# A change to a kernel

A Trainium2 kernel in raw Bass. Each change is traced through the code before it is run; then its result is given, and at the end why.

## The inputs

From the reference program:

~~~python
kernel_name = 'mk_prb_d1_jaxref_r4_b26716'
_drawn_inputs = setup_inputs
def setup_inputs(seed: int=0):
    np.random.seed(seed)
    _w = jnp.asarray
    def _L0_attn_setup():
        import jax, jax.numpy as jnp
        import numpy as np
        import math
        D_MODEL = 512
        NUM_HEADS = 16
        HEAD_DIM = D_MODEL // NUM_HEADS
        key = jax.random.key(seed)
        k_x, k_wqkv, k_bqkv, k_wo, k_bo = jax.random.split(key, 5)
        B, S = (2, 512)
        scale = 1.0 / math.sqrt(D_MODEL)
        return {'x': jax.random.normal(k_x, (B, S, D_MODEL), dtype=jnp.float32), 'w_qkv': jax.random.normal(k_wqkv, (3 * D_MODEL, D_MODEL), dtype=jnp.float32) * scale, 'b_qkv': jax.random.normal(k_bqkv, (3 * D_MODEL,), dtype=jnp.float32) * 0.01, 'w_out': jax.random.normal(k_wo, (D_MODEL, D_MODEL), dtype=jnp.float32) * scale, 'b_out': jax.random.normal(k_bo, (D_MODEL,), dtype=jnp.float32) * 0.01}
    _L0_attn_in = _L0_attn_setup()
    def _L0_ffn_setup():
        import jax, jax.numpy as jnp
        import numpy as np
        HIDDEN = 512
        INTER = 1408
        B, S = (2, 512)
        def _ternary(key, shape):
            return jax.random.randint(key, shape, -1, 2).astype(jnp.float32)
        key = jax.random.key(seed)
        ks = jax.random.split(key, 7)
        x = jax.random.normal(ks[0], (B, S, HIDDEN), dtype=jnp.float32)
        gate_w = _ternary(ks[1], (INTER, HIDDEN))
        up_w = _ternary(ks[2], (INTER, HIDDEN))
        down_w = _ternary(ks[3], (HIDDEN, INTER))
        gate_s = jax.random.uniform(ks[4], (INTER,), minval=0.01, maxval=0.1, dtype=jnp.float32)
        up_s = jax.random.uniform(ks[5], (INTER,), minval=0.01, maxval=0.1, dtype=jnp.float32)
        down_s = jax.random.uniform(ks[6], (HIDDEN,), minval=0.01, maxval=0.1, dtype=jnp.float32)
        return {'x': x, 'gate_w': gate_w, 'up_w': up_w, 'down_w': down_w, 'gate_s': gate_s, 'up_s': up_s, 'down_s': down_s}
    _L0_ffn_in = _L0_ffn_setup()
    _d = {'L0_attn_x': _L0_attn_in['x'], 'L0_attn_w_qkv': _L0_attn_in['w_qkv'], 'L0_attn_b_qkv': _L0_attn_in['b_qkv'], 'L0_attn_w_out': _L0_attn_in['w_out'], 'L0_attn_b_out': _L0_attn_in['b_out'], 'L0_ffn_gate_w': _L0_ffn_in['gate_w'], 'L0_ffn_up_w': _L0_ffn_in['up_w'], 'L0_ffn_down_w': _L0_ffn_in['down_w'], 'L0_ffn_gate_s': _L0_ffn_in['gate_s'], 'L0_ffn_up_s': _L0_ffn_in['up_s'], 'L0_ffn_down_s': _L0_ffn_in['down_s']}
    _x0 = _d['L0_attn_x']
    _d['L0_attn_x'] = jax.random.normal(jax.random.fold_in(jax.random.key(seed), 1), (16, 512, 512), dtype=_x0.dtype)
    del _x0
    return _d
def setup_inputs(seed=0):
    import zlib
    import numpy as np
    out = dict(_drawn_inputs(seed))
    spreads = {}
    factors = {'L0_attn_b_qkv': 8.0, 'L0_attn_b_out': 8.0}
    for name, (base, spread) in spreads.items():
        noise = np.random.default_rng([zlib.crc32(name.encode()), seed]).standard_normal(out[name].shape)
        drawn = base * np.exp(spread * noise) if base else spread * noise
        out[name] = jnp.asarray(drawn.astype(out[name].dtype))
    for name, factor in factors.items():
        out[name] = (out[name] * factor).astype(out[name].dtype)
    return out
~~~

## The kernel

This version passes the check below. Parts that the changes do not touch are left out, as marked.

~~~python
from contextlib import ExitStack
import math
import concourse.bass as bass
from concourse import mybir
F32 = mybir.dt.float32
F16 = mybir.dt.float16
I32 = mybir.dt.int32
ALU = mybir.AluOpType
ACT = mybir.ActivationFunctionType
AX = mybir.AxisListType.X
P = 128
B, S, D = 16, 512, 512
H, HD = 16, 32
FF = 1408
EPS = 1e-5
DC = D // P
TT = S // P
NT = FF // P
E3 = 3 * D
HG = P // HD
HC = HD + 2
OW = 2 * HC
HSHIFT = 2.0 ** -7
SUM_SHIFT = 2.0 ** -14
MASK = -2.0 ** 100
NOMAX = 2.0 ** 126
UNITS = [(kind, 2 * pair + e) for pair in range(2) for kind, e in
         (("U3", 0), ("U20", 0), ("U3", 1), ("U20", 1), ("U1", 0))]
NU = len(UNITS)
NCH = 2 * NU
CW = 1024
CB = CW // P
LAG_V = 2
FIRST_BY_DVE = 3
PE_PAD = 15
BUSY_NONE = 7
BUSY_SCALE = 13
BUSY_SCORES = {6: 5}
BUSY_VALUES = {(0, 5): 10}
def regions(unit):
    kind, g = UNITS[unit]
    if kind == "U3":
        return [(g, 3, 0)]
    if kind == "U20":
        return [(g, 0, 0), (g, 2, P)]
    return [(g, 1, 0), (g + 1, 1, 2 * P)]
def pieces(s):
    return [(jj, g, qt, jj * 512 + col) for jj in range(2) for g, qt, col in regions(s // 2)]
PIECES_UNTIL = [sum(len(pieces(i)) for i in range(s + 1)) for s in range(NCH)]
# ... lines 50 to 64 left out
PLANS = {"none": PLAN_NONE, "first": PLAN_FIRST, "mid": PLAN, "last": PLAN_LAST, "tail": PLAN_TAIL}
PARTS = dict(v=3, q=3, k=3, r=3, s=3, g=2, u=2, o=3, d=6, D=6)
TILE_ORDER = [0, 2, 3, 1]
def has(mode, kind):
    if kind in "obf":
        return mode != "first"
    if kind == "D":
        return mode == "tail"
    if kind in "rsyYxRnl":
        return mode in ("first", "mid")
    if kind in "hHtOPSwBC":
        return mode == "first"
# ... lines 77 to 79 left out
def o_rank(mode, t):
    return TILE_ORDER.index(t) if mode == "tail" else t
BEFORE = {"first": "none", "mid": "mid", "last": "mid", "tail": "last"}
def lay_out(mode):
    items, seen, placed, ends = [], {}, {}, {}
    for s, text in enumerate(PLANS[mode]):
# ... lines 86 to 90 left out
        for i, item in enumerate(parts):
# ... lines 92 to 95 left out
            placed.setdefault(place, []).append((items.index(item), seen[item]))
            seen[item] += 1
            if seen[item] == PARTS[item[0]]:
                ends.setdefault(place, []).append(items.index(item))
    assert all(seen[kind, i] == PARTS[kind] for kind, i in items)
    return items, placed, ends
MODES = ("none", "first", "mid", "last", "tail")
ITEMS, PLACED, ENDS = ({m: lay_out(m)[i] for m in MODES} for i in range(3))
assert len(ITEMS["mid"]) % 3 == 0
BASE = {"none": -len(ITEMS["first"]) - len(ITEMS["none"]), "first": -len(ITEMS["first"]), "mid": 0, "last": 0,
        "tail": len(ITEMS["last"])}
def bank_of(mode, n):
    return 5 + (BASE[mode] + n) % 3
def bank_at(mode, kind, i):
    return bank_of(mode, ITEMS[mode].index((kind, i)))
# ... lines 111 to 168 left out
TABLES = {
    "none": dict(DVE=DVE_NONE, ACT=ACT_NONE, POOL=POOL_NONE),
    "first": dict(DVE=DVE_FIRST, ACT=ACT_FIRST, POOL=POOL_FIRST), "mid": dict(DVE=DVE_MID, ACT=ACT_MID, POOL=POOL_MID),
    "last": dict(DVE=DVE_LAST, ACT=ACT_LAST, POOL=POOL_LAST), "tail": dict(DVE=DVE_TAIL, ACT=ACT_TAIL, POOL=POOL_TAIL),
# ... lines 173 to 176 left out
def read_places(engine, mode):
    places = {}
    for s, text in enumerate(TABLES[mode][engine]):
        parts = text.split("|")
        assert len(parts) == steps(engine, mode)
        for place, part in enumerate(parts):
            places[s, place] = [(w[0], int(w[1:])) for w in part.split() if mode == "none" or has(mode, w[0])]
    return places
READ_PLACES = {(e, m): read_places(e, m) for e in STEPS for m in ("none", "first", "mid", "last", "tail")}
V_COUNT = {2: 1, 3: 2, 0: 3, 1: 4}
PER = dict(
    qk_ready=2 * DC, qk_hi=2 * DC, qk_lo=2 * DC, v_ready=TT, v_hi=TT, v_lo=TT,
    s_ready=NU, s_max=PIECES_UNTIL[-1], exp_done=2 * NCH, p_hi=NCH, p_lo=NCH, pt0=16 * NCH, pt1=16 * NCH,
    pv_ready=NCH, o_sum=NCH, o_recip=NCH, o_norm=NCH, o_hi=NCH, o_lo=NCH, turned01=32, turned23=32,
    gate_ready=NT, up_ready=NT, tanh_done=NT, gated=NT, hidden=NT, h_hi=NT, h_lo=NT,
    down_ready=TT, ffn_scaled=TT, proj_ready=TT, out_added=TT, x_plus_bias=TT, x_plus_ffn=TT,
    res_loaded=16, out_stored=16 * TT, x_loaded=16, x_turned=16 * TT,
    ln_stats=TT, ln_moments=TT, ln_vareps=1, ln_rstd=1, ln_norm=TT, ln_hi=TT, ln_lo=TT,
)
def at(b, name, n):
    return b * PER[name] + n
QKV, GATE, UP, OUT, DOWN = range(5)
BLOCKS = [3 * DC, NT, NT, DC, NT]
WB = 512
# ... lines 201 to 211 left out
for n in range(0, DC, 2):
    lay_group(OUT, n, n + 1)
for n in range(0, NT, 2):
    lay_group(DOWN, *range(n, min(n + 2, NT)))
GROUPS_OF = [[n for n, g in enumerate(GROUPS) if g[0] == i] for i in range(5)]
OUTS_GROUPS = GROUPS_OF[OUT] + GROUPS_OF[DOWN]
MAX_COL = {QKV: 0, "hidden": 1, GATE: 2, UP: 3, OUT: 4, DOWN: 5, "bias": 6}
SMALLS = 3 * DC + 2 * NT
UNFLAGGED = 3
LO_W = 64
LO_CHUNKS = (0, 8)
POOL_GROUPS = (8, 12)
def pool_groups(until=len(GROUPS)):
    first, end = (6 + n for n in POOL_GROUPS)
    return max(0, min(end, until) - first)
def groups_until(*kinds):
    return max(max(GROUPS_OF[i]) for i in kinds) + 1
def ready_with(i, n):
    return max(k for k, (_, first, _) in enumerate(GROUPS) if first <= AT_BLOCK[i, n]) + 1
FFN_IN_MAX_ITEM = 8
def block_program(nc, x, w_qkv, gate, up, w_out, down, smalls, b_out, down_s, out):
    with ExitStack() as ctx:
        def sb(name, shape, dt=F32):
            return ctx.enter_context(nc.sbuf_tensor(name, shape, dt))
# ... lines 236 to 239 left out
        vv = sb("vv", [P, TT, H, OW], F16)
# ... lines 241 to 244 left out
        region_a = sb("region_a", [P, 2 * TT * D], F16)
        region_b = sb("region_b", [P, TT, D])
        ffn_out = sb("ffn_out", [P, TT, D])
        o_hl = sb("o_hl", [P, DC, TT, 2, P], F16)
# ... lines 249 to 252 left out
        bout_bc = sb("bout_bc", [P, D])
        downs_bc = sb("downs_bc", [P, D])
# ... lines 255 to 269 left out
        cst = sb("cst", [P, 8])
        lo_max = sb("lo_max", [LO_W, 2])
        lo_flag = sb("lo_flag", [P, 2])
        stats = sb("stats", [P, TT, 6])
        moments = sb("moments", [P, TT, 2])
        vareps = sb("vareps", [P, TT])
        minus_half = sb("minus_half", [P, TT])
        rstd = sb("rstd", [P, TT])
        ps = ctx.enter_context(nc.psum_tensor("ps", [P, 8, 512], F32))
        o_t = region_a[:, :].rearrange("p (c t w n) -> p c t w n", c=DC, t=TT, w=2)
        x_hl = region_a[:, :].rearrange("p (t w n) -> p t w n", w=2, t=TT)
        x_in = res = region_b
# ... lines 282 to 284 left out
        def h_t(w, f, toks=slice(0, S)):
# ... lines 286 to 292 left out
        turned_max = ps[0:2, 4, 0:P]
        spread_two = ps[:, 4, P:P + 2]
        summed_lo = ps[0:1, 4, 510:512]
        squared_lo = ps[0:LO_W, 4, 408:408 + LO_W]
        def weight(i, w, n, col, width):
            start = 2 * WB * AT_BLOCK[i, n] + WB * w + col
            return memory[:, start:start + width]
        def o_slot(i, n):
            return ps[:, 4, i * OW:i * OW + n]
        def o_halves(n):
            return ps[:, 4, 0:n * OW].rearrange("p (s two c) -> p s c two", two=2, c=HC)[:, :, 0:HD + 1, :]
        def o_sums(n):
            return ps[:, 4, 4 * OW:4 * OW + n * (HD + 1)].rearrange("p (s c) -> p s c", c=HD + 1)
        def o_dst(s, w):
            kind, g = UNITS[s // 2]
            cols = slice(2 * HD * (s % 2), 2 * HD * (s % 2) + 2 * HD)
            if kind == "U3":
                return o_hl[:, g, 2:3, w, cols].rearrange("p t (j d) -> p j t d", d=HD)
            if kind == "U20":
                return o_hl[:, g, 0:2, w, cols].rearrange("p t (j d) -> p j t d", d=HD)
            return o_hl[:, g:g + 2, 3, w, cols].rearrange("p e (j d) -> p j e d", d=HD)
# ... lines 314 to 316 left out
        sem = {n: ctx.enter_context(nc.semaphore(n)) for n in PER}
        weights_loaded = [ctx.enter_context(nc.semaphore(f"weights_loaded{i}")) for i in range(5)]
        qkv_loaded = [ctx.enter_context(nc.semaphore(f"qkv_loaded{k}")) for k in range(3)]
        first_loaded = [ctx.enter_context(nc.semaphore(f"first_loaded{t}")) for t in range(TT - 1)]
        smalls_loaded = ctx.enter_context(nc.semaphore("smalls_loaded"))
        gate_loaded_last = ctx.enter_context(nc.semaphore("gate_loaded_last"))
        up_loaded_last = ctx.enter_context(nc.semaphore("up_loaded_last"))
        qkv_max = ctx.enter_context(nc.semaphore("qkv_max"))
        ffn_in_max = ctx.enter_context(nc.semaphore("ffn_in_max"))
        outs_sums = ctx.enter_context(nc.semaphore("outs_sums"))
        max_found = ctx.enter_context(nc.semaphore("max_found"))
        qkv_batch = ctx.enter_context(nc.semaphore("qkv_batch"))
        ffn_in_batch = ctx.enter_context(nc.semaphore("ffn_in_batch"))
        outs_batch = ctx.enter_context(nc.semaphore("outs_batch"))
        max_turned = ctx.enter_context(nc.semaphore("max_turned"))
        scaling = ctx.enter_context(nc.semaphore("scaling"))
        two_spread = ctx.enter_context(nc.semaphore("two_spread"))
        lo_summed = ctx.enter_context(nc.semaphore("lo_summed"))
        qkv_scaled = ctx.enter_context(nc.semaphore("qkv_scaled"))
        ffn_in_scaled = ctx.enter_context(nc.semaphore("ffn_in_scaled"))
        outs_scaled = ctx.enter_context(nc.semaphore("outs_scaled"))
        w_hi_done = ctx.enter_context(nc.semaphore("w_hi_done"))
        w_lo_done = ctx.enter_context(nc.semaphore("w_lo_done"))
        w_scaled = ctx.enter_context(nc.semaphore("w_scaled"))
        w_lo_pool = ctx.enter_context(nc.semaphore("w_lo_pool"))
        lo_found = ctx.enter_context(nc.semaphore("lo_found"))
# ... lines 343 to 348 stand in the diff
        wait_over = {e: ctx.enter_context(nc.semaphore(f"wait_over_{e}")) for e in ("dve", "pool", "sp")}
        block = ctx.enter_context(nc.Block())
        N_CONSTS = 9
        N_QKV_SCALED = 6
        N_FFN_IN_SCALED = 4
        def bank_user(mode, n):
            if n >= 3:
                return ITEMS[mode][n - 3], 0
            if mode == "none":
                return None, 0
            return ITEMS[BEFORE[mode]][n - 3], int(mode != "first")
        def wait_lo(engine, groups):
# ... lines 361 to 369 left out
        def _(sp):
            for t in range(TT):
                sp.dma_start(x_in[:, t, :], x[0].rearrange("(t p) n -> p t n", p=P)[:, t, :])\
                  .then_inc(first_loaded[t] if t < TT - 1 else sem["x_loaded"], 16)
            def load_run(dst, src, done):
                sp.dma_start(dst, src).then_inc(done, 16)
            sp.dma_start(smalls_in[:, :], smalls).then_inc(smalls_loaded, 16)
# ... lines 377 to 384 left out
            def turn_x(b, tiles=range(TT)):
                for t in tiles:
                    sp.wait_ge(sem["ln_lo"], at(b, "ln_lo", t + 1)).then_inc(wait_over["sp"], 1)
                    sp.dma_start_transpose(
# ... lines 389 to 393 left out
            load_run(float32_of(AT_BLOCK[OUT, 0], DC), w_out, weights_loaded[OUT])
            load_run(float32_of(AT_BLOCK[DOWN, 0], NT), down, weights_loaded[DOWN])
            for dst, src in [(bout_bc[:, :], b_out.partition_broadcast(P)),
                             (downs_bc[:, :], down_s.partition_broadcast(P))]:
                sp.dma_start(dst, src, allow_slow_non_contiguous=True).then_inc(smalls_loaded, 16)
            def turn_o(c, name):
                sp.dma_start_transpose(o_t[:, c, :, :, :].rearrange("p t w n -> p (t w) n"),
                                       o_hl[:, c, :, :, :].rearrange("p t w n -> p (t w n)"))\
                  .then_inc(sem[name], 16)
            def turn_o_tiles(tiles, done):
                for c in (2, 3):
                    sp.dma_start_transpose(o_t[:, c, tiles, :, :].rearrange("p t w n -> p (t w) n"),
                                           o_hl[:, c, tiles, :, :].rearrange("p t w n -> p (t w n)"))\
                      .then_inc(done, 16)
            def period(b, mode):
                cur, prev, nxt = mode != "tail", mode != "first", mode in ("first", "mid")
                for s in range(NCH if cur else TAIL_SLOTS):
                    if s == 0 and not prev:
                        sp.wait_ge(sem["ln_lo"], at(b, "ln_lo", TT))
                        sp.dma_start(x_in[:, :, :], x[b + 1].rearrange("(t p) n -> p t n", p=P))\
                          .then_inc(sem["x_loaded"], 16)
                    if s == 0 and prev and cur:
                        sp.wait_ge(sem["ln_lo"], at(b, "ln_lo", TT))
                        sp.dma_start(res[:, :, :], x[b - 1].rearrange("(t p) n -> p t n", p=P))\
                          .then_inc(sem["res_loaded"], 16)
                    if s in (0, 1) and not cur:
                        sp.wait_ge(sem["o_lo"], at(b - 1, "o_lo", NCH - 2 + 2 * s)).then_inc(wait_over["sp"], 1)
                        if s == 0:
                            turn_o_tiles(slice(0, TT - 1), sem["turned23"])
                        else:
                            turn_o_tiles(slice(TT - 1, TT), turned_last)
                    if s == 2 and prev and cur:
                        sp.wait_ge(sem["o_lo"], at(b - 1, "o_lo", NCH)).then_inc(wait_over["sp"], 1)
                        turn_o(2, "turned23")
                        turn_o(3, "turned23")
                    if s in ((5, 6) if cur else (1, 2)) and prev:
# ... lines 430 to 438 stand in the diff
                          .then_inc(sem["res_loaded"], 16)
                    if s == 8 and nxt and prev:
                        sp.wait_ge(sem["out_stored"], at(b - 1, "out_stored", 16 * TT))
                        sp.dma_start(x_in[:, :, :], x[b + 1].rearrange("(t p) n -> p t n", p=P))\
                          .then_inc(sem["x_loaded"], 16)
                    if s == 13 and not prev:
                        sp.wait_ge(sem["up_ready"], at(b, "up_ready", NT)).then_inc(wait_over["sp"], 1)
                        turn_x(b + 1)
                    if s in (14, 15) and prev and nxt:
                        sp.wait_ge(sem["up_ready"], at(b, "up_ready", NT)).then_inc(wait_over["sp"], 1)
                        turn_x(b + 1, (0,) if s == 14 else range(1, TT))
                    if s == (18 if nxt else 13) and cur:
                        if nxt:
                            sp.wait_ge(sem["x_turned"], at(b + 1, "x_turned", 16 * TT)).then_inc(wait_over["sp"], 1)
                        else:
                            sp.wait_ge(sem["proj_ready"], at(b - 1, "proj_ready", TT)).then_inc(wait_over["sp"], 1)
                        sp.wait_ge(sem["o_lo"], at(b, "o_lo", NCH // 2)).then_inc(wait_over["sp"], 1)
                        turn_o(0, "turned01")
                        turn_o(1, "turned01")
                    if cur:
                        i, name = s % 2, f"pt{s % 2}"
                        if s >= 2:
                            sp.wait_ge(sem["pv_ready"], at(b, "pv_ready", s - 1)).then_inc(wait_over["sp"], 1)
                        elif prev:
                            sp.wait_ge(sem["pv_ready"], at(b - 1, "pv_ready", NCH + s - 1))\
                              .then_inc(wait_over["sp"], 1)
                        sp.wait_ge(sem["p_hi"], at(b, "p_hi", s + 1)).then_inc(wait_over["sp"], 1)
                        sp.dma_start_transpose(p_t[:, i, 0, :, :], phl[:, i, 0, :]).then_inc(sem[name], 16)
                        sp.wait_ge(sem["p_lo"], at(b, "p_lo", s + 1)).then_inc(wait_over["sp"], 1)
                        sp.dma_start_transpose(p_t[:, i, 1, :, :], phl[:, i, 1, :]).then_inc(sem[name], 16)
            period(0, "first")
            with nc.Fori(1, B - 1, engines=type(mybir.ALL_ENGINES)([sp.engine]), hint_back_edge=True) as b:
# ... lines 471 to 477 stand in the diff
                return nc.tensor.matmul(o, lhsT=l, rhs=r, start=start, stop=stop, skip_group_check=True)
            has_lo = {}
            def keep_busy(o, count, operand=None):
                w = weight(QKV, 0, 0, 0, WB) if operand is None else operand
                for _ in range(count):
                    mm(o, w[:, 0:P], w, True, True)
            def qk_part(bank, kind, t, k):
                a, v = [(0, 0), (1, 0), (0, 1)][k]
                block = DC if kind in "ks" else 0
                for c in range(DC):
                    last = mm(ps[:, bank, :], weight(QKV, a, block + c, t * P, P), x_t[:, v, c, :],
                              k == 0 and c == 0, k == 2 and c == DC - 1)
                if k == 2:
                    last.then_inc(sem["qk_ready"], 1)
            def v_part(bank, t, k):
                a, v = [(0, 0), (1, 0), (0, 1)][k]
                for c in range(DC):
                    last = mm(ps[:, bank, :], x_t[:, v, c, t * P:(t + 1) * P], weight(QKV, a, 2 * DC + c, 0, D),
                              k == 0 and c == 0, k == 2 and c == DC - 1)
                if k == 2:
                    last.then_inc(sem["v_ready"], 1)
            def ffn_part(bank, i, f, k, name, flagged):
                def low_half():
                    for c in range(DC):
                        mm(ps[:, bank, :], weight(i, 1, f, c * P, P), x_t[:, 0, c, :], False, False)
                for c in range(DC):
                    last = mm(ps[:, bank, :], weight(i, 0, f, c * P, P), x_t[:, k, c, :], k == 0 and c == 0,
                              k == 1 and c == DC - 1)
                if k == 1:
                    last.then_inc(sem[name], 1)
# ... lines 508 to 512 left out
            def down_part(b, bank, t, k):
                toks = slice(t * P, (t + 1) * P)
# ... lines 515 to 520 left out
                for i in tiles:
                    last = mm(ps[:, bank, :], h_t(w, i, toks), weight(DOWN, 0, i, 0, D), k == 0 and i == 0,
                              k == 5 and i == NT - 1)
                if k == 4:
                    with pe.If(has_lo["down"] != 0):
                        for i in range(NT):
                            mm(ps[:, bank, :], h_t(0, i, toks), weight(DOWN, 1, i, 0, D), False, False)
                if k == 5:
                    last.then_inc(sem["down_ready"], 1)
            def project(bank, t, k):
                a, v = [(0, 0), (1, 0), (0, 1)][k]
                for c in range(DC):
                    last = mm(ps[:, bank, :], o_t[:, c, TILE_ORDER.index(t), v, :], weight(OUT, a, c, 0, D),
# ... lines 534 to 539 stand in the diff
                    return
                kind, i = user
                r, m = row_of(b - ago, kind), BEFORE[mode] if ago else mode
                if kind == "v":
                    pe.wait_ge(sem["v_lo"], at(r, "v_lo", V_COUNT[i]))
                elif kind == "g":
                    pe.wait_ge(sem["gated"], at(r, "gated", i + 1))
                elif kind == "u":
                    pe.wait_ge(sem["hidden"], at(r, "hidden", i + 1))
                elif kind == "o":
                    pe.wait_ge(sem["out_added"], at(r, "out_added", o_rank(m, i) + 1))
                elif kind in "dD":
                    pe.wait_ge(sem["ffn_scaled"], at(r, "ffn_scaled", i + 1))
                else:
                    pe.wait_ge(sem["qk_lo"], at(r, "qk_lo", qk_count(kind, i)))
            def scores(b, mode, u):
# ... lines 556 to 560 left out
                elif mode != "first":
                    pe.wait_ge(sem["s_max"], at(b - 1, "s_max", PIECES_UNTIL[-1]))
                for group, qt, col in regions(u):
                    w = (qt + 1) * P
                    for n, (a, v) in enumerate([(0, 0), (1, 0), (0, 1)]):
                        for j in range(HG):
                            rows = slice(j * HD, (j + 1) * HD)
                            last = mm(ps[:, j, col:col + w], qk[rows, group, 0, a, qt * P:(qt + 1) * P],
                                      qk[rows, group, 1, v, 0:w], n == 0, n == 2)
                last.then_inc(sem["s_ready"], 1)
            def values(r, s):
                if s == 0:
                    pe.wait_ge(sem["v_lo"], at(r, "v_lo", TT))
                    if isinstance(r, int) and r == 0:
                        pe.wait_ge(outs_scaled, 3)
                if s:
                    pe.wait_ge(sem["o_norm"], at(r, "o_norm", s))
                elif not (isinstance(r, int) and r == 0):
                    pe.wait_ge(sem["o_norm"], at(r - 1, "o_norm", NCH))
                if isinstance(r, int) and r == 0 and s in LO_CHUNKS:
                    square_lo(LO_CHUNKS.index(s))
                if isinstance(r, int) and r == 0 and s - 1 in LO_CHUNKS:
                    sum_lo(LO_CHUNKS.index(s - 1))
                if isinstance(r, int) and (r, s) in BUSY_VALUES:
                    keep_busy(ps[:, 4, :], BUSY_VALUES[r, s])
                pe.wait_ge(sem[f"pt{s % 2}"], at(r, f"pt{s % 2}", 32 * (s // 2 + 1)))
                for i, (jj, g, qt, col) in enumerate(pieces(s)):
                    h = HG * g + 2 * (s % 2) + jj
                    for kt in range(qt + 1):
                        j = col // P + kt
                        mm(o_slot(i, OW), p_t[:, s % 2, 0, j, :], vv[:, kt, h, :], kt == 0, False)
                        last = mm(o_slot(i, HC), p_t[:, s % 2, 1, j, :], vv[:, kt, h, 0:HC], False, kt == qt)
                last.then_inc(sem["pv_ready"], 1)
# ... lines 594 to 605 left out
            def square_lo(col):
                if col == 0:
                    wait_lo(pe, groups_until(GATE, UP))
                    blocks = range(AT_BLOCK[GATE, 0], AT_BLOCK[OUT, 0])
# ... lines 610 to 612 left out
                for n in blocks:
                    for c in range(0, WB, LO_W):
                        half = area(2 * WB * n + WB + c, LO_W)
                        mm(squared_lo, half, half, n == blocks[0] and c == 0,
# ... lines 617 to 626 left out
            pe.wait_ge(sem["x_turned"], at(0, "x_turned", 16 * TT))
            keep_busy(ps[:, bank_of("none", 0), :], BUSY_NONE, x_t[:, 0, 0, :])
            for n, (kind, i) in enumerate(ITEMS["none"]):
                if n == FFN_IN_MAX_ITEM:
                    turn_max(1)
                wait_lo(pe, ready_with(QKV, DC * "qkv".index(kind) + DC - 1))
# ... lines 633 to 640 left out
            def period(b, mode):
                cur, prev, nxt = mode != "tail", mode != "first", mode in ("first", "mid")
                def fill(s, place):
                    for n, k in PLACED[mode].get((s, place), []):
                        kind, i = ITEMS[mode][n]
                        bank = bank_of(mode, n)
                        if mode == "first" and k == 0 and kind in "gu":
                            wait_lo(pe, ready_with(UP if kind == "u" else GATE, i))
                        if mode == "first" and k == 0 and (kind, i) == ("g", UNFLAGGED):
# ... lines 650 to 652 left out
                        if mode == "first" and k == 0 and (kind, i) == ("d", 0):
# ... lines 654 to 656 left out
                            for j, (a, v) in enumerate([(0, 0), (1, 0), (0, 1)]):
                                for c in range(DC):
                                    last = mm(ps[:, bank, :], bv_hl[:, a, c, :], weight(OUT, v, c, 0, D),
                                              j == 0 and c == 0, j == 2 and c == DC - 1)
                            last.then_inc(bias_ready, 1)
# ... lines 662 to 664 left out
                        elif kind in "qkrs":
                            if kind == "r" and k == 0:
                                pe.wait_ge(sem["x_turned"], at(b + 1, "x_turned", 16 * TT))
                            qk_part(bank, kind, i, k)
                        elif kind == "g":
                            ffn_part(bank, GATE, i, k, "gate_ready", mode != "first" or i >= UNFLAGGED)
                        elif kind == "u":
                            ffn_part(bank, UP, i, k, "up_ready", mode != "first" or i >= UNFLAGGED)
                        elif kind == "d":
                            down_part(b, bank, i, k)
                        elif kind == "D":
                            down_part(b - 1, bank, i, k)
                        else:
                            if i == 0 and k == 0:
                                pe.wait_ge(sem["turned01"], at(b - 1, "turned01", 32))
# ... lines 680 to 686 stand in the diff
                    keep_busy(ps[:, bank_of(mode, n), :], count)
                for s in range(NCH if cur else TAIL_SLOTS):
                    if mode == "first" and s in BUSY_SCORES:
                        busy_in_next(s, BUSY_SCORES[s])
                    if cur and s % 2 == 0:
                        scores(b, mode, s // 2)
                    if mode == "first" and s == 1:
                        turn_max(2)
                    fill(s, 0)
                    fill(s, 1)
                    if mode == "first" and s == 1:
                        busy_in_next(s + 1, BUSY_SCALE)
                        spread(2)
                    if s >= LAG_V and cur:
                        values(b, s - LAG_V)
                    elif s < LAG_V and prev:
                        values(b - 1, NCH + s - LAG_V)
                    fill(s, 2)
            period(0, "first")
            with nc.Fori(1, B - 1, engines=type(mybir.ALL_ENGINES)([pe.engine]), hint_back_edge=True) as b:
                period(b, "mid")
            period(B - 1, "last")
            period(B, "tail")
        @block.scalar
        def _(act):
# ... lines 712 to 726 left out
            def qk_hi(r, bank, kind, t):
                act.wait_ge(sem["qk_ready"], at(r, "qk_ready", qk_count(kind, t)))
                tile = t + (DC if kind in "ks" else 0)
                nc.scalar.activation(qk[:, t, int(kind in "ks"), 0, :], ps[:, bank, :], ACT.Identity,
                                     bias=bqkv[:, tile:tile + 1]).then_inc(sem["qk_hi"], 1)
            def v_hi(b, bank, t):
                act.wait_ge(sem["v_ready"], at(b, "v_ready", V_COUNT[t]))
                if t < 2 and not (isinstance(b, int) and b == 0):
                    act.wait_ge(sem["pv_ready"], at(b - 1, "pv_ready", NCH))
                nc.scalar.copy(vv[:, t, :, 0:HD], ps[:, bank, :].rearrange("p (h d) -> p h d", h=H))\
                    .then_inc(sem["v_hi"], 1)
            for t in range(TT):
# ... lines 739 to 767 left out
            def period(b, mode):
                cur, prev, nxt = mode != "tail", mode != "first", mode in ("first", "mid")
                def tanh(bank, f):
# ... lines 771 to 775 left out
                    nc.scalar.activation(hidden_tmp[:, f % 2, :], ps[:, bank, :], ACT.Tanh,
# ... lines 777 to 801 left out
                def exponent(s, jj):
                    todo = pieces(s)
                    for i, (bank, g, qt, col) in enumerate(todo):
                        if bank == jj:
                            cols = p32[:, s % 2, col:col + (qt + 1) * P]
                            act.wait_ge(sem["s_max"], at(b, "s_max", PIECES_UNTIL[s] - len(todo) + i + 1))
                            last = nc.scalar.activation(cols, cols, ACT.Exp, scale=-1.0, bias=nmax[:, s % 2, i:i + 1])
                    last.then_inc(sem["exp_done"], 1)
                def p_hi(s):
# ... lines 811 to 814 left out
                    elif prev:
                        act.wait_ge(sem[name], at(b - 1, name, 16 * NCH))
                    nc.scalar.copy(phl[:, s % 2, 0, :], p32[:, s % 2, :]).then_inc(sem["p_hi"], 1)
                def o_hi(r, s):
                    act.wait_ge(sem["o_norm"], at(r, "o_norm", s + 1))
                    if s == 0 and r is b and prev:
                        act.wait_ge(sem["turned01"], at(b - 1, "turned01", 32))
                    if s == NCH // 2 and r is b and prev:
                        act.wait_ge(sem["turned23"], at(b - 1, "turned23", 32))
                    nc.scalar.copy(o_dst(s, 0), o_src(s)).then_inc(sem["o_hi"], 1)
                for s in range(NCH if cur else TAIL_SLOTS):
                    take(s, 0)
                    if cur:
                        exponent(s, 0)
                    take(s, 1)
                    if cur:
                        exponent(s, 1)
                    take(s, 2)
                    if cur:
                        p_hi(s)
                    take(s, 3)
                    if s >= LAG_V and cur:
                        o_hi(b, s - LAG_V)
                    elif s < LAG_V and prev:
                        o_hi(b - 1, NCH + s - LAG_V)
                    take(s, 4)
            period(0, "first")
            with nc.Fori(1, B - 1, engines=type(mybir.ALL_ENGINES)([act.engine]), hint_back_edge=True) as b:
                period(b, "mid")
            period(B - 1, "last")
            period(B, "tail")
        @block.vector
        def _(dve):
            v = nc.vector
            def ffn_in_group_max(n):
                i, block, count = GROUPS[n]
                last = gate_loaded_last if i == GATE else up_loaded_last
                dve.wait_ge(weights_loaded[i] if count == 2 else last, 16)
                v.tensor_reduce(group_max[:, n:n + 1], float32_of(block, count), AX, ALU.max,
                                apply_absolute_value=True).then_inc(ffn_in_max, 1)
            def power_of_two(nth, shift=1.0):
# ... lines 856 to 859 left out
                v.tensor_scalar(peak, peak, 2.0 ** -60, shift, ALU.max, ALU.mult).then_inc(scaling, 1)
# ... lines 861 to 864 left out
                v.tensor_scalar(diagonal[:, nth, :], identity[0:2, 0:2], power, None, ALU.mult).then_inc(scaling, 1)
            def invert(nth, done):
                cols = slice(2 * nth, 2 * nth + 2)
                dve.wait_ge(two_spread, nth + 1)
                v.reciprocal(inv[:, cols], spread_two).then_inc(done, 2)
                v.tensor_copy(two[:, cols], spread_two).then_inc(done, 1)
# ... lines 871 to 874 left out
            def split_lo(n):
                i, block, count = GROUPS[n]
                dve.wait_ge(w_hi_done, n + 1)
                v.scalar_tensor_tensor(out=part_of(1, block, count),
                                       in0=float32_of(block, count).rearrange("p (j n) -> p j n", n=WB),
                                       scalar=inv[:, MAX_COL[i]:MAX_COL[i] + 1], in1=part_of(0, block, count),
                                       op0=ALU.mult, op1=ALU.subtract).then_inc(w_lo_done, 1)
            def prepare_smalls():
                dve.wait_ge(smalls_loaded, 16)
                hid, bias = MAX_COL["hidden"], MAX_COL["bias"]
                v.tensor_tensor(h_scale[:, :], gs[:, :], us[:, :], ALU.mult).then_inc(max_found, 1)
# ... lines 886 to 890 left out
            def prepare_qkv():
# ... lines 892 to 905 left out
                v.tensor_scalar(bqkv[:, :], bqkv[:, :], inv[:, 0:1], None, ALU.mult).then_inc(qkv_scaled, 1)
                v.tensor_scalar(h_scale[:, :], h_scale[:, :], inv[:, hid:hid + 1], HSHIFT, ALU.mult, ALU.mult)\
                    .then_inc(qkv_scaled, 1)
                v.tensor_scalar(cst[:, 0:1], two[:, 0:1], two[:, 0:1], -1.0 / math.sqrt(HD), ALU.mult, ALU.mult)\
                    .then_inc(qkv_scaled, 1)
                dve.wait_ge(qkv_scaled, N_QKV_SCALED)
            def scale_ffn_in():
                invert(1, ffn_in_scaled)
                v.tensor_scalar(tanh_scale[:, :], gs[:, :], two[:, 2:3], 0.5, ALU.mult, ALU.mult)\
                    .then_inc(ffn_in_scaled, 1)
            def max_outs():
                dve.wait_ge(outs_sums, len(OUTS_GROUPS))
                for n in (OUT, DOWN):
# ... lines 919 to 921 left out
            def scale_outs():
                invert(2, outs_scaled)
                v.tensor_tensor(cst[:, 1:2], two[:, 0:1], two[:, 4:5], ALU.mult).then_inc(outs_scaled, 1)
                v.tensor_scalar(cst[:, 2:3], two[:, 1:2], two[:, 2:3], 0.5 / HSHIFT, ALU.mult, ALU.mult)\
                    .then_inc(outs_scaled, 1)
                dve.wait_ge(outs_scaled, 5)
                v.tensor_scalar(cst[:, 2:3], cst[:, 2:3], two[:, 3:4], two[:, 5:6], ALU.mult, ALU.mult)\
                    .then_inc(outs_scaled, 1)
                dve.wait_ge(outs_scaled, 6)
            def split_bias():
                for c in range(DC):
                    col = bqkv[:, 2 * DC + c:2 * DC + c + 1]
                    v.tensor_scalar(bv_hl[:, 0, c, :], causal[:, 0:P], col, None, ALU.add).then_inc(bv_split, 1)
                for c in range(DC):
                    col = bqkv[:, 2 * DC + c:2 * DC + c + 1]
                    dve.wait_ge(bv_split, c + 1)
                    v.tensor_scalar(bv_hl[:, 1, c, :], bv_hl[:, 0, c, :], col, -1.0, ALU.subtract, ALU.mult)\
                        .then_inc(bv_split, 1)
            def fold_bias():
                dve.wait_ge(bias_ready, 1)
                dve.wait_ge(smalls_loaded, 16 * 3)
                bank = bank_of("first", ITEMS["first"].index(("d", 0)))
                v.scalar_tensor_tensor(out=bout_bc[:, :], in0=ps[:, bank, :],
                                       scalar=cst[:, 1:2], in1=bout_bc[:, :], op0=ALU.mult, op1=ALU.add)\
# ... lines 946 to 949 left out
            def ln_variance(b):
                for t in range(TT):
                    dve.wait_ge(sem["ln_stats"], at(b, "ln_stats", t + 1)).then_inc(wait_over["dve"], 1)
                    v.bn_aggr(moments[:, t, :], stats[:, t, :]).then_inc(sem["ln_moments"], 1)
                dve.wait_ge(sem["ln_moments"], at(b, "ln_moments", TT))
                v.tensor_scalar(vareps[:, :], moments[:, :, 1], EPS, None, ALU.add).then_inc(sem["ln_vareps"], 1)
            def qk_lo(r, bank, kind, t):
                dve.wait_ge(sem["qk_hi"], at(r, "qk_hi", qk_count(kind, t)))
                tile, side = t + (DC if kind in "ks" else 0), int(kind in "ks")
                v.scalar_tensor_tensor(out=qk[:, t, side, 1, :], in0=ps[:, bank, :], scalar=bqkv[:, tile:tile + 1],
                                       in1=qk[:, t, side, 0, :], op0=ALU.add, op1=ALU.subtract)\
                    .then_inc(sem["qk_lo"], 1)
            def v_lo(b, bank, t):
                dve.wait_ge(sem["v_hi"], at(b, "v_hi", V_COUNT[t]))
                v.tensor_tensor(vv[:, t, :, HC:HC + HD], ps[:, bank, :].rearrange("p (h d) -> p h d", h=H),
                                vv[:, t, :, 0:HD], ALU.subtract).then_inc(sem["v_lo"], 1)
            for t in range(TT):
                if t < TT - 1:
# ... lines 968 to 974 left out
            for t in range(FIRST_BY_DVE):
                v.tensor_scalar(x_in[:, t, :], x_in[:, t, :], moments[:, t, 0:1], rstd[:, t:t + 1],
                                ALU.subtract, ALU.mult).then_inc(sem["ln_norm"], 1)
# ... lines 978 to 1000 left out
            def period(b, mode):
                cur, prev, nxt = mode != "tail", mode != "first", mode in ("first", "mid")
                def gated(bank, f):
                    dve.wait_ge(sem["tanh_done"], at(b, "tanh_done", f + 1))
                    v.scalar_tensor_tensor(out=hidden_tmp[:, f % 2, :], in0=hidden_tmp[:, f % 2, :], scalar=1.0,
                                           in1=ps[:, bank, :], op0=ALU.add, op1=ALU.mult).then_inc(sem["gated"], 1)
                def hidden(bank, f):
                    dve.wait_ge(sem["gated"], at(b, "gated", f + 1))
                    dve.wait_ge(sem["up_ready"], at(b, "up_ready", f + 1))
                    v.scalar_tensor_tensor(out=hidden_tmp[:, f % 2, :], in0=hidden_tmp[:, f % 2, :],
                                           scalar=h_scale[:, f:f + 1], in1=ps[:, bank, :], op0=ALU.mult,
                                           op1=ALU.mult).then_inc(sem["hidden"], 1)
                def scale_down(r, bank, t):
                    dve.wait_ge(sem["down_ready"], at(r, "down_ready", t + 1))
                    v.scalar_tensor_tensor(out=ffn_out[:, t, :], in0=ps[:, bank, :], scalar=cst[:, 2:3],
# ... lines 1016 to 1025 stand in the diff
                        if kind == "v":
                            v_lo(b, bank_at(mode, kind, i), i)
                        elif kind in "qkrs":
                            qk_lo(row_of(b, kind), bank_at(mode, kind, i), kind, i)
                        elif kind == "g":
                            gated(bank_at(mode, kind, i), i)
                        elif kind == "u":
                            hidden(bank_at(mode, kind, i), i)
                        elif kind in "dD":
                            scale_down(row_of(b, kind), bank_at(mode, kind, i), i)
                        elif kind == "o":
                            combine(bank_at(mode, kind, i), i)
                        elif kind == "y":
# ... lines 1039 to 1051 left out
                        elif kind == "B":
# ... lines 1053 to 1055 left out
                def bank_max(s, jj):
                    todo = pieces(s)
                    if jj == 0:
                        if s >= 2:
                            dve.wait_ge(sem["p_lo"], at(b, "p_lo", s - 1)).then_inc(wait_over["dve"], 1)
                        elif prev:
                            dve.wait_ge(sem["p_lo"], at(b - 1, "p_lo", NCH + s - 1)).then_inc(wait_over["dve"], 1)
                        dve.wait_ge(sem["s_ready"], at(b, "s_ready", s // 2 + 1)).then_inc(wait_over["dve"], 1)
                    for i, (bank, g, qt, col) in enumerate(todo):
                        if bank == jj:
                            w = (qt + 1) * P
                            v.tensor_tensor_reduce(p32[:, s % 2, col:col + w],
                                                   ps[:, 2 * (s % 2) + jj, col - 512 * jj:col - 512 * jj + w],
                                                   causal[:, S - w:S], cst[:, 0:1], NOMAX, ALU.add, ALU.min,
                                                   nmax[:, s % 2, i:i + 1]).then_inc(sem["s_max"], 1)
                def attention_out(r, s):
                    n = len(pieces(s))
                    dve.wait_ge(sem["pv_ready"], at(r, "pv_ready", s + 1))
                    v.tensor_reduce(o_sums(n), o_halves(n), AX, ALU.add).then_inc(sem["o_sum"], 1)
                    if isinstance(r, int) and r == 0 and s in LO_CHUNKS:
                        col = LO_CHUNKS.index(s)
                        v.tensor_reduce(lo_max[:, col:col + 1], squared_lo, AX, ALU.max).then_inc(lo_found, 1)
                    if isinstance(r, int) and r == 0 and s - 1 in LO_CHUNKS:
                        copy_flag(LO_CHUNKS.index(s - 1))
# ... lines 1080 to 1084 left out
                    elif r is not b or prev:
                        dve.wait_ge(sem["o_lo"], at(r - 1, "o_lo", NCH + s - 1))
                    v.tensor_tensor(o32[:, s % 2, 0:n, :], o_sums(n)[:, :, 0:HD],
                                    l_recip[:, 0:n].unsqueeze(2).to_broadcast([P, n, HD]), ALU.mult)\
                        .then_inc(sem["o_norm"], 1)
                for s in range(NCH if cur else TAIL_SLOTS):
                    take(s, 0)
                    if cur:
                        bank_max(s, 0)
                    take(s, 1)
                    if cur:
                        bank_max(s, 1)
                    take(s, 2)
                    if s >= LAG_V and cur:
                        attention_out(b, s - LAG_V)
                    elif s < LAG_V and prev:
                        attention_out(b - 1, NCH + s - LAG_V)
                    take(s, 3)
            period(0, "first")
            with nc.Fori(1, B - 1, engines=type(mybir.ALL_ENGINES)([dve.engine]), hint_back_edge=True) as b:
                period(b, "mid")
            period(B - 1, "last")
            period(B, "tail")
        @block.gpsimd
        def _(pool):
# ... lines 1110 to 1121 left out
            for n, sign in enumerate((1, -1)):
# ... lines 1123 to 1128 left out
            def normalise(b, t):
                pool.wait_ge(sem["ln_rstd"], at(b, "ln_rstd", 1)).then_inc(wait_over["pool"], 1)
                g.tensor_scalar(x_in[:, t, :], x_in[:, t, :], moments[:, t, 0:1], rstd[:, t:t + 1],
                                ALU.subtract, ALU.mult).then_inc(sem["ln_norm"], 1)
# ... lines 1133 to 1136 left out
            def scale_group(n):
# ... lines 1138 to 1140 left out
                g.tensor_tensor(w32, w32, inv[:, MAX_COL[i]:MAX_COL[i] + 1].to_broadcast([P, count * WB]), ALU.mult)\
# ... lines 1142 to 1151 left out
            for t in range(FIRST_BY_DVE, TT):
                normalise(0, t)
            for t in range(TT):
# ... lines 1155 to 1160 left out
            def period(b, mode):
                cur, prev, nxt = mode != "tail", mode != "first", mode in ("first", "mid")
# ... lines 1163 to 1173 left out
                def add_bias(r, t):
                    pool.wait_ge(sem["res_loaded"], at(r, "res_loaded", 16))
                    g.tensor_tensor(res[:, t, :], res[:, t, :], bout_bc[:, :], ALU.add)\
                        .then_inc(sem["x_plus_bias"], 1)
                def add_ffn(t):
                    pool.wait_ge(sem["x_plus_bias"], at(b - 1, "x_plus_bias", t + 1))
                    pool.wait_ge(sem["ffn_scaled"], at(b - 1, "ffn_scaled", t + 1))
                    g.tensor_tensor(res[:, t, :], res[:, t, :], ffn_out[:, t, :], ALU.add)\
                        .then_inc(sem["x_plus_ffn"], 1)
# ... lines 1183 to 1202 left out
                for s in range(NCH if cur else TAIL_SLOTS):
                    take(s, 0)
                    if cur:
                        p_lo(s)
                    take(s, 1)
                    if s >= LAG_V and cur:
                        o_lo(b, s - LAG_V)
                    elif s < LAG_V and prev:
                        o_lo(b - 1, NCH + s - LAG_V)
                    take(s, 2)
            period(0, "first")
            with nc.Fori(1, B - 1, engines=type(mybir.ALL_ENGINES)([pool.engine]), hint_back_edge=True) as b:
                period(b, "mid")
            period(B - 1, "last")
            period(B, "tail")
def kernel(L0_attn_x, L0_attn_w_qkv, L0_attn_b_qkv, L0_attn_w_out, L0_attn_b_out, L0_ffn_gate_w, L0_ffn_up_w,
# ... lines 1219 to 1223 left out
    def blocks(w_t, chunks, width):
        rows, cols = w_t.shape
        return w_t.reshape(rows // P // chunks, chunks, P, cols // width, width).transpose(2, 0, 3, 1, 4).reshape(P, -1)
    def columns(v):
        return np.asarray(v).reshape(-1, P).T
    arrays = {
        "x": L0_attn_x, "w_qkv": blocks(np.asarray(L0_attn_w_qkv).T, DC, D),
        "gate": blocks(np.asarray(L0_ffn_gate_w).T, DC, P), "up": blocks(np.asarray(L0_ffn_up_w).T, DC, P),
        "w_out": blocks(np.asarray(L0_attn_w_out).T, DC, D), "down": blocks(np.asarray(L0_ffn_down_w).T, 1, D),
# ... lines 1233 to 1241 left out
~~~

## The check

Each version is built for the chip and then run in the instruction-level simulator with its race detector on. The run must end, and the outputs must be finite and agree with the reference within bounds. A version can fail by a data race, a semaphore race, a deadlock, NaN or inf, wrong values, a read of memory that it has not written, or a refusal by the build. The simulator fills memory that was never written with NaN and refuses most reads of bytes that still belong to an earlier tile.

## Change 1, to the kernel above

~~~diff
--- before.py
+++ after.py
@@ -343,6 +343,8 @@
         flags_done = ctx.enter_context(nc.semaphore("flags_done"))
         consts_done = ctx.enter_context(nc.semaphore("consts_done"))
         turned_last = ctx.enter_context(nc.semaphore("turned_last"))
+        half_ready = ctx.enter_context(nc.semaphore("half_ready"))
+        half_added = ctx.enter_context(nc.semaphore("half_added"))
         bv_split = ctx.enter_context(nc.semaphore("bv_split"))
         bias_ready = ctx.enter_context(nc.semaphore("bias_ready"))
         bias_folded = ctx.enter_context(nc.semaphore("bias_folded"))
@@ -430,9 +432,15 @@
                         half = s - (5 if cur else 1)
                         for n in range(2 * half, 2 * half + 2):
                             t = n if cur else TILE_ORDER[n]
-                            sp.wait_ge(sem["out_added"], at(b - 1, "out_added", n + 1))
-                            sp.dma_start(out[b - 1].rearrange("(t p) n -> p t n", p=P)[:, t, :], res[:, t, :])\
-                              .then_inc(sem["out_stored"], 16)
+                            rows = out[b - 1].rearrange("(t p) n -> p t n", p=P)[:, t, :]
+                            if not cur and n == TT - 1:
+                                sp.wait_ge(half_added, 1)
+                                sp.dma_start(rows[:, 0:D // 2], res[:, t, 0:D // 2]).then_inc(sem["out_stored"], 16)
+                                sp.wait_ge(sem["out_added"], at(b - 1, "out_added", n + 1))
+                                sp.dma_start(rows[:, D // 2:D], res[:, t, D // 2:D]).then_inc(sem["out_stored"], 16)
+                            else:
+                                sp.wait_ge(sem["out_added"], at(b - 1, "out_added", n + 1))
+                                sp.dma_start(rows, res[:, t, :]).then_inc(sem["out_stored"], 16)
                     if s == 8 and cur and prev and not nxt:
                         sp.wait_ge(sem["out_stored"], at(b - 1, "out_stored", 16 * TT))
                         sp.dma_start(res[:, :, :], x[b].rearrange("(t p) n -> p t n", p=P))\
@@ -471,7 +479,7 @@
                 period(b, "mid")
             period(B - 1, "last")
             period(B, "tail")
-            sp.wait_ge(sem["out_stored"], B * PER["out_stored"])
+            sp.wait_ge(sem["out_stored"], B * PER["out_stored"] + 16)
         @block.tensor
         def _(pe):
             def mm(o, l, r, start, stop):
@@ -534,6 +542,13 @@
                               k == 0 and c == 0, k == 2 and c == DC - 1)
                 if k == 2:
                     last.then_inc(sem["proj_ready"], 1)
+            def project_half(bank, t, half):
+                cols = slice(half * D // 2, (half + 1) * D // 2)
+                for j, (a, v) in enumerate([(0, 0), (1, 0), (0, 1)]):
+                    for c in range(DC):
+                        last = mm(ps[:, bank, cols], o_t[:, c, TILE_ORDER.index(t), v, :],
+                                  weight(OUT, a, c, half * D // 2, D // 2), j == 0 and c == 0, j == 2 and c == DC - 1)
+                last.then_inc(sem["proj_ready"] if half else half_ready, 1)
             def bank_free(b, mode, n):
                 user, ago = bank_user(mode, n)
                 if user is None:
@@ -680,7 +695,10 @@
                                 pe.wait_ge(sem["turned23"], at(b - 1, "turned23", 32))
                             elif i == 1 and k == 0 and not cur:
                                 pe.wait_ge(turned_last, 32)
-                            project(bank, i, k)
+                            if cur or i != TILE_ORDER[-1]:
+                                project(bank, i, k)
+                            elif k < 2:
+                                project_half(bank, i, k)
                 def busy_in_next(s, count):
                     n = min(n for (slot, _), parts in PLACED[mode].items() if slot >= s for n, k in parts if k == 0)
                     bank_free(b, mode, n)
@@ -1016,10 +1034,18 @@
                                            in1=downs_bc[:, :], op0=ALU.mult, op1=ALU.mult)\
                         .then_inc(sem["ffn_scaled"], 1)
                 def combine(bank, t):
+                    first = 0
+                    if not cur and t == TILE_ORDER[-1]:
+                        first = D // 2
+                        dve.wait_ge(half_ready, 1)
+                        dve.wait_ge(sem["x_plus_ffn"], at(b - 1, "x_plus_ffn", t + 1))
+                        v.scalar_tensor_tensor(out=res[:, t, 0:first], in0=ps[:, bank, 0:first], scalar=cst[:, 1:2],
+                                               in1=res[:, t, 0:first], op0=ALU.mult, op1=ALU.add)\
+                            .then_inc(half_added, 1)
                     dve.wait_ge(sem["proj_ready"], at(b - 1, "proj_ready", o_rank(mode, t) + 1))
                     dve.wait_ge(sem["x_plus_ffn"], at(b - 1, "x_plus_ffn", t + 1))
-                    v.scalar_tensor_tensor(out=res[:, t, :], in0=ps[:, bank, :], scalar=cst[:, 1:2],
-                                           in1=res[:, t, :], op0=ALU.mult, op1=ALU.add)\
+                    v.scalar_tensor_tensor(out=res[:, t, first:D], in0=ps[:, bank, first:D], scalar=cst[:, 1:2],
+                                           in1=res[:, t, first:D], op0=ALU.mult, op1=ALU.add)\
                         .then_inc(sem["out_added"], 1)
                 def take(s, place):
                     for kind, i in READ_PLACES["DVE", mode][s, place]:
~~~

### Trace

1. Hunks in diff order.
 - Two new semaphores: `half_ready`, `half_added`.
 - SP: in the tail (`not cur`) the store of the last tile (n = 3, t = `TILE_ORDER[3]` = 1) becomes two DMAs of 256 columns. Each adds 16 to `out_stored`.
 - SP: the final wait rises by 16.
 - PE: new `project_half(bank, t, half)` writes `ps[:, bank, cols]` and increments `half_ready` or `proj_ready`.
 - PE: the fill of "o" items calls `project` or `project_half`. For tile 1 in the tail, k = 0 and 1 are the halves and k = 2 is empty.
 - DVE: `combine` for tile 1 in the tail reads `ps[:, bank, 0:256]` after `half_ready`, updates `res[:, 1, 0:256]` and increments `half_added`. It then does 256:512 after `proj_ready`.

2. Semaphore totals. `PER["out_stored"]` is 16·4 = 64, so 16 batches give 1024. The extra DMA adds 16, and the last wait is `B * PER["out_stored"] + 16` = 1040. Earlier waits on `out_stored` sit at s == 8 under `cur`. They concern batches before the tail, so the extra 16 cannot satisfy them early. The final wait demands the full sum of every DMA, so partial engine completions from two DMAs cannot meet it. This closes.

3. Does `half_ready` reach 1 exactly once? `project_half` runs only when `not cur` and `i == TILE_ORDER[-1]`. `PARTS["o"]` is 3, so k takes 0, 1, 2, and `elif k < 2` runs halves 0 and 1. Half 0 increments `half_ready` once and half 1 increments `proj_ready` once. `project` would have given `proj_ready` one increment at k == 2, so the tail still totals 4. `combine` waits for `o_rank("tail", 1) + 1` = 4 on `proj_ready`. `half_added` gets one increment and SP waits for 1. These counts close.

4. Slices. `half * D // 2` is 0 or 256 and `(half + 1) * D // 2` is 256 or 512. `weight(OUT, a, c, half * D // 2, D // 2)` takes 256 columns from column 0 or 256 of a 512-wide block, inside the block. The output is 256 fp32 columns, within one 2 KiB bank. Twelve matmuls cover the pairs (0,0), (1,0), (0,1) over four chunks, the same products as `project`. `o_t[:, c, TILE_ORDER.index(1), v, :]` is slot 3, delivered by `turn_o_tiles(slice(TT - 1, TT), turned_last)`. PE waits `turned_last` ≥ 32 at k == 0, and half 1 follows on the same queue. Operands are legal and written.

5. Accumulation bits. Half 1's first matmul has start=True and clears the `has_written` bits of the whole bank. Does that harm half 0? Half 0 has had its last matmul, and the Trainium skill's PSUM page says only bits are cleared, not data. No later matmul adds to columns 0:256. Numerically this is sound.

6. SBUF side. DVE writes `res[:, 1, 0:256]` after `x_plus_ffn` ≥ t + 1 = 2 above the base, the same level as the existing wait, which covers Pool's `add_ffn(1)` if tiles are added in index order; that table is left out, but the old code rested on the same level for the full row. SP reads those columns after `half_added`. DVE's second operation touches 256:512, disjoint from what the first DMA reads. The second DMA waits `out_added` at n + 1 = 4. This closes.

7. PSUM side: can PE and DVE be in the same bank together? PE's sequence for item ("o", 1) is:
 - k = 0: `bank_free`, `turned_last` wait, then 12 matmuls to `ps[:, bank, 0:256]`, the last with `half_ready` + 1;
 - k = 1: `project_half(bank, i, 1)`, 12 matmuls to `ps[:, bank, 256:512]`, the last with `proj_ready` + 1.
 DVE's sequence is `dve.wait_ge(half_ready, 1)`, the `x_plus_ffn` wait, then `scalar_tensor_tensor(... in0=ps[:, bank, 0:first] ...)`. Only after that comes the `proj_ready` wait.
 `bank` is `bank_of(mode, n)` on PE and `bank_at(mode, kind, i)` on DVE, which are the same number for the same item, one of 5, 6, 7. Both touch all 128 partitions, so they share all four quadrants of that bank.

8. Is there any line making PE wait before half 1? `half_added` is waited on only by SP. In `project_half` there is no wait. The "o" branch's printed waits are for `turned01`, `turned23` and `turned_last`, each at k == 0. `bank_free` concerns the bank's previous user. Could `values` intervene with a helpful wait? In the tail `values(b - 1, ...)` runs for s = 0, 1. `turned_last` needs `o_lo` of all NCH chunks, hence every `values` of the last batch, so no `values` remains between k = 0 and k = 1. A later `bank_free` for another item could wait on `ffn_scaled` or `out_added` of an earlier user, but neither says that the half read has finished: DVE reaches that read only on `half_ready`, and its `out_added` for tile 1 comes after `proj_ready`, hence after half 1. No order exists in this direction.

9. Does disjointness of columns save it? The PSUM page of the Trainium skill says a TensorE write and a VectorE read of one bank and quadrant at the same time collide, even at disjoint columns, and that guarding must be by bank × quadrant. The fused read starts upon half 0's completion, just when PE streams half 1. The overlap is the purpose of the change. Timing might avoid it only if `x_plus_ffn` came late, and even then nothing orders the pair.

10. Is the surrounding code guarded by bank? `values` waits `o_norm` before reusing bank 4, although columns of `o_sums` and `o_slot` partly differ. Each item's own result is read from its bank only after the item's final part: `proj_ready`, `down_ready` and `qk_ready` fire at the last part. The changed code is the departure from that discipline.

11. Deadlock: PE never waits on `half_added`, DVE waits on increments that PE makes unconditionally after waits already present, and SP waits for DVE in program order. No cycle.

12. Weighing. Counts, slices, values and SBUF hazards close. The one fault is the unordered read by DVE of `ps[:, bank, 0:256]` against PE's writes to `ps[:, bank, 256:512]` in the same bank and partitions. Nothing orders the pair on any schedule, and the two are likely to overlap. The forecast is a data race in the form of a PSUM bank conflict; the remaining doubt is whether the detector treats disjoint columns of a bank as a conflict.

Verdict before the run: it fails with a data race (chance of passing: 14 in 100).

### Result

The version failed with a data race.

~~~text
PsumBankConflict: PSUM bank conflict (core 0): DVE READ(ps) and the earlier PE WRITE(ps) both use PSUM bank 6, partitions 0-31, and nothing orders them: the earlier instruction is PE instruction #15858 and engine DVE is only synchronized with PE instructions through #15846.
Prior Instruction I-5083 :  PE Matmult out=[dt.float32@ps_set+3328:[[4096, 128], [1, 256]]] in=[dt.float16@memory_set+38144:[[61440, 128], [1, 256]], dt.float16@region_a_set+3968:[[4096, 128], [1, 128]]] start_tensor_calc=False stop_tensor_calc=True tile_size=(128, 128) tile_position=(0, 0)  update:S[proj_ready]++1
Current Instruction I-7861 : DVE TensorScalarPtr wait:S[x_plus_ffn]>=62 out=[dt.float32@region_b_set+512:[[2048, 128], [1, 256]]] in=[dt.float32@ps_set+3072:[[4096, 128], [1, 256]], dt.float32@cst_set+1:[[8, 128], [1, 1]], dt.float32@region_b_set+512:[[2048, 128], [1, 256]]] op0=AluOpType.mult reverse0=False op1=AluOpType.add reverse1=False apply_transpose=False is_tensor_scalar_addr=False is_scalar_tensor_tensor=True is_tensor_tensor_scan=False negate_second_output=False  update:S[half_added]++1
~~~

## Trying a fix

Steps 7 to 9 found this. `ps_set+3072` is DVE's half 0 read in bank 6; `ps_set+3328` is PE's half 1 write there. DVE is synchronized through #15846, twelve matmuls before #15858. Half 1 needs another bank: waiting on `half_added` would serialize the halves, while score bank 0 is past use.

~~~diff
--- before.py
+++ after.py
@@ -699,5 +699,7 @@
                                 project(bank, i, k)
                             elif k < 2:
-                                project_half(bank, i, k)
+                                if k:
+                                    pe.wait_ge(sem["s_max"], at(b - 1, "s_max", PIECES_UNTIL[-1]))
+                                project_half(0 if k else bank, i, k)
                 def busy_in_next(s, count):
                     n = min(n for (slot, _), parts in PLACED[mode].items() if slot >= s for n, k in parts if k == 0)
@@ -1045,5 +1047,5 @@
                     dve.wait_ge(sem["proj_ready"], at(b - 1, "proj_ready", o_rank(mode, t) + 1))
                     dve.wait_ge(sem["x_plus_ffn"], at(b - 1, "x_plus_ffn", t + 1))
-                    v.scalar_tensor_tensor(out=res[:, t, first:D], in0=ps[:, bank, first:D], scalar=cst[:, 1:2],
+                    v.scalar_tensor_tensor(out=res[:, t, first:D], in0=ps[:, 0 if first else bank, first:D], scalar=cst[:, 1:2],
                                            in1=res[:, t, first:D], op0=ALU.mult, op1=ALU.add)\
                         .then_inc(sem["out_added"], 1)
~~~

Half 0 keeps its item bank and half 1 writes bank 0, so DVE's early read shares no bank with PE's writes. The full `s_max` count orders bank 0 after its last score read, and `proj_ready` orders the second DVE read. No semaphore total changes, and `out_added` still follows both reads. The risk is a left-out tail use of bank 0, or a hidden fault in the split stores; both look unlikely. Chance of passing: 90 in 100.

The patched version passed the check.

The run confirms that the two halves no longer share a bank unordered and that the split stores pass the check; the patched version was not run on a chip. The patch cures the fault and keeps the overlap of DVE's first read with half 1. It gives up only bank 0 as an idle bank in the tail. No run tested the `s_max` wait alone, so its need is not proven. Making PE wait for `half_added` before half 1 is another place to mend.

## Why change 1 failed

The rule goes by bank and 32-partition quadrant, not by columns; it comes from the message and from the Trainium skill's PSUM page. Before the change, `proj_ready` rose only after the last `project` part, and DVE read only after that. A chip would be harmed if the accesses overlap: by that page they raise `PSUM_COLLISION`, and the reader mostly gets wrong data. Not run on a chip.

The trace in hindsight. The forecast was right. Steps 7 to 9 decided it, and they hold. Step 4 is false in one point: `turn_o_tiles` fills slot 3 only for chunks 2 and 3. Chunks 0 and 1 come from `turn_o(0, "turned01")` and `turn_o(1, "turned01")` in the period before, and PE waits for `turned01` at the first "o" item, so its conclusion stands. Step 10 understates its example: with at most four pieces, `o_slot` ends at column 4·68 = 272, where `o_sums` begins, so those columns are wholly disjoint. The counts of steps 2 and 3 come out the same when recounted: 16·64 + 16 = 1040 on `out_stored`, and three tile increments plus one from half 1 give 4 on `proj_ready`. The patched version leaves both totals alone, and it passed. The first result settles the doubt left in step 12: the checker does count disjoint columns of a bank as a conflict. Step 6 rested on a left-out Pool table for the order of `add_ffn`, and said so. Step 7 placed `bank_free` at k = 0 although that call in `fill` is left out; the message confirms that no order existed.

To carry over. When a matmul output is split so that another engine reads the first part while PE writes the second, check that the parts lie in different PSUM banks or different 32-partition quadrants, or that PE waits for the read; disjoint columns of one bank in the same quadrant do not suffice.
